# A change to a kernel

A Trainium2 kernel in raw Bass. Each change is traced through the code before it is run; then its result is given, and at the end why.

## The inputs

From the reference program:

~~~python
kernel_name = 'mk_conv_preact_d2_conv_nchw256_r2_909901'
_drawn_inputs = setup_inputs
def setup_inputs(seed: int=0):
    np.random.seed(seed)
    _w = jnp.asarray
    def _rec_inputs():
        import jax
        import jax.numpy as jnp
        _gk = jax.random.key(seed)
        x = -0.000125 + 0.9999 * jax.random.normal(jax.random.fold_in(_gk, 1), (2, 128, 128, 128), jnp.float32)
        return x
    x = _rec_inputs()
    def _L0_conv_setup():
        import jax, jax.numpy as jnp
        import numpy as np
        DIM = 128
        NUM_HEADS = 16
        WS = 8
        key = jax.random.key(seed)
        ks = jax.random.split(key, 6)
        B, C, H, W = (2, DIM, 128, 128)
        std = 1.0 / np.sqrt(C)
        x = jax.random.normal(ks[0], (B, C, H, W), dtype=jnp.float32)
        ac_w = jax.random.normal(ks[1], (C,), dtype=jnp.float32) * std
        ac_b = jax.random.normal(ks[2], (C,), dtype=jnp.float32) * 0.01
        qkv_w = jax.random.normal(ks[3], (3 * C, C), dtype=jnp.float32) * std
        proj_w = jax.random.normal(ks[4], (C, C), dtype=jnp.float32) * std
        proj_b = jax.random.normal(ks[5], (C,), dtype=jnp.float32) * 0.01
        return {'x': x, 'ac_w': ac_w, 'ac_b': ac_b, 'qkv_w': qkv_w, 'proj_w': proj_w, 'proj_b': proj_b}
    _L0_conv_all = _L0_conv_setup()
    _L0_conv_in = {k: v for k, v in _L0_conv_all.items() if k in ('ac_w', 'ac_b', 'qkv_w', 'proj_w', 'proj_b')}
    del _L0_conv_all
    def _L1_conv_setup():
        import jax, jax.numpy as jnp
        import numpy as np
        key = jax.random.key(seed)
        k1, k2, k3 = jax.random.split(key, 3)
        B, C, H, Wd = (16, 128, 56, 56)
        inp = jax.random.normal(k1, (B, C, H, Wd), dtype=jnp.float32)
        W = jax.random.normal(k2, (C, C, 3, 3), dtype=jnp.float32) / np.sqrt(C * 9)
        bias = jax.random.uniform(k3, (C, 1, 1), dtype=jnp.float32)
        return {'inp': inp, 'W': W, 'bias': bias}
    _L1_conv_all = _L1_conv_setup()
    _L1_conv_in = {k: v for k, v in _L1_conv_all.items() if k in ('W', 'bias')}
    del _L1_conv_all
    return {'x': x, 'L0_conv_ac_w': _L0_conv_in['ac_w'], 'L0_conv_ac_b': _L0_conv_in['ac_b'], 'L0_conv_qkv_w': _L0_conv_in['qkv_w'], 'L0_conv_proj_w': _L0_conv_in['proj_w'], 'L0_conv_proj_b': _L0_conv_in['proj_b'], 'L1_conv_W': _L1_conv_in['W'], 'L1_conv_bias': _L1_conv_in['bias']}
def setup_inputs(seed=0):
    import zlib
    import numpy as np
    out = dict(_drawn_inputs(seed))
    spreads = {}
    factors = {'L0_conv_ac_b': 40.345, 'L0_conv_proj_b': 5.661}
    for name, (base, spread) in spreads.items():
        noise = np.random.default_rng([zlib.crc32(name.encode()), seed]).standard_normal(out[name].shape)
        drawn = base * np.exp(spread * noise) if base else spread * noise
        out[name] = jnp.asarray(drawn.astype(out[name].dtype))
    for name, factor in factors.items():
        out[name] = (out[name] * factor).astype(out[name].dtype)
    return out
~~~

## The kernel

This version passes the check below. Parts that the changes do not touch are left out, as marked.

~~~python
from contextlib import ExitStack
import concourse.bass as bass
from concourse import mybir
F32 = mybir.dt.float32
F16 = mybir.dt.float16
ALU = mybir.AluOpType
ACT = mybir.ActivationFunctionType
AX = mybir.AxisListType
P = 128
BATCH = 2
C = 128
SIDE = 128
PIX = SIDE * SIDE
HEADS, HD, WS = 16, 8, 8
WIN = WS * WS
GROUPS, GC = 32, 4
EPS = 1e-5
UW = 8
UT = UW * WIN
UCOL = UW * WS
ACROSS = SIDE // UCOL
UNITS = PIX // UT
HR, HG, HJ = 2, 4, 2
# ... lines 24 to 26 left out
ROWS = HJ * HD * PARTS
HROWS = HD * PARTS
HP = HEADS // 2
VC = 4 * HD
HALF = 256
BUFS = 3
# ... lines 33 to 35 left out
PAIR_MAX = 4096.0
# ... lines 37 to 39 left out
CROWS = 8
CUNITS = SIDE // CROWS
XROWS = CROWS + 1
RING = 2 * CROWS + 2
OUTS = 2
WIDE = SIDE + 2
TAPS = 9
PLANES = 4
# ... lines 48 to 55 stand in the diff
    stackd = nc.dram_tensor("stack_scratch", [BUFS, 2, P, PARTS, UT], F16, kind="Internal").ap()
    ctx = ExitStack()
    with ctx:
        def sb(name, shape, dt=F32):
            return ctx.enter_context(nc.sbuf_tensor(name, shape, dt))
        img = sb("img", [P, SIDE, SIDE])
        k_pl = sb("k_pl", [P, BUFS, HG, UT], F16)
        q_bd = sb("q_bd", [P, BUFS, HR, HG, HJ, UT], F16)
        v_ext = sb("v_ext", [P, BUFS, UW, HP // HJ, HJ + 1, VC // 2])
# ... lines 65 to 69 left out
        pw = sb("pw", [P, P])
        c_hi = sb("c_hi", [P, MATS, P], F16)
        c_lo = sb("c_lo", [P, MATS, P], F16)
        adds = sb("adds", [P, HJ, VC])
        ident = sb("ident", [P, P])
        share = sb("share", [P, P])
        vecs = sb("vecs", [P, 4])
        st = sb("st", [P, UNITS, 6])
# ... lines 78 to 81 left out
        ws = sb("ws", [P, 9])
# ... lines 83 to 87 left out
        def part(at, n):
            return work[:, at:at + n]
        probs = [part(2048 * h, 2048).rearrange("p (s t) -> p s t", s=2) for h in range(2)]
        guess = [part(4096 + HALF * h, HALF) for h in range(2)]
        o_n = part(4608, 512)
        res = part(5120, 512)
        quot = [part(5632 + 2 * HALF * h, 2 * HALF) for h in range(2)]
        scaled = [quot[h][:, 0:HALF] for h in range(2)]
        near = [quot[h][:, HALF:2 * HALF] for h in range(2)]
        ahead = [part(6656 + e * 1024, 1024) for e in range(2)]
        cx = part(8960, XROWS * WIDE).rearrange("p (r c) -> p r c", r=XROWS)
        plane = [part(i * XROWS * (SIDE // 2), XROWS * (SIDE // 2)).rearrange("p (r c) -> p r c", r=XROWS) for i in range(PLANES)]
# ... lines 100 to 111 stand in the diff
        M_B = PV_B + 1
        NORM, SIDE_NORM, SIDE_SC = 0, ST_B, 12
        names = {}
        def sem(name, per=1):
            s = ctx.enter_context(nc.semaphore(name))
            names[name] = (s, per)
            return s
        aff_done = sem("aff_done"); gpre_done = sem("gpre_done"); g32_done = sem("g32_done")
        g_hi_done = sem("g_hi_done"); g_lo_done = sem("g_lo_done")
        q_done = sem("q_done"); k_done = sem("k_done"); v_done = sem("v_done")
        q_hi_done = sem("q_hi_done"); q_lo_done = sem("q_lo_done")
        k_hi_done = sem("k_hi_done"); k_lo_done = sem("k_lo_done")
        v_out = sem("v_out", 4)
        q_sent = sem("q_sent", 32); k_sent = sem("k_sent", 32)
        q_in = sem("q_in", 64); k_in = sem("k_in", 32)
        s_done = sem("s_done", 4); max_done = sem("max_done", 4)
        mt_done = sem("mt_done"); m_hi_done = sem("m_hi_done"); m_lo_done = sem("m_lo_done")
# ... lines 129 to 151 stand in the diff
            eng.wait_ge(s, unit * per + (AHEAD * per + (per if k is None else k)))
        def pixels(u):
            return (u // ACROSS) * WS, (u % ACROSS) * UCOL
# ... lines 155 to 165 left out
        def iterations(b, one, late=None, at=0):
            for i in range(0 if b else -FIRST, UNITS + LAST):
                if i == at and late:
                    late()
                def live(lead):
                    d = i + lead
                    return 0 <= d < (UNITS if b or i >= UNITS else BATCH * UNITS)
                one(i, (i + b * UNITS) % BUFS, live)
# ... lines 174 to 178 left out
        def ring_rows(t):
            at = CROWS * (t % 2)
# ... lines 181 to 185 left out
        def outputs(buf, s):
            return buf.rearrange("p r (c e) -> p (r c) e", e=2)[:, :, s]
        def halves(buf):
            return buf.rearrange("p r (c e) -> p e (r c)", e=2)
        def v_heads(c, e):
            return ps[64 * e:64 * e + 64, GA, :].rearrange("p (a c k j d) -> p a c k j d", a=PAIRS, c=2, j=HJ, d=HD)[:, :, c, :, :, :]
        def v_columns(c, e, buf):
            return v_ext[64 * c:64 * c + 64, buf, e:UW:2, :, 0:HJ + 1:HJ, HD * c:HD * c + HD]
        A_SLOPE, A_OFF, A_MEAN, C_SLOPE, C_OFF, C_MINUS = 0, 1, 2, 3, 4, 5
# ... lines 195 to 211 stand in the diff
                    after(sp, lo, d)
                    to = stackd[md, which]
                    sp.dma_start(to[:, 0:2, :], qk[:, 2 * which:2 * which + 2, :]).then_inc(sent, 16)
                    sp.dma_start(to[:, 2, :], qk[:, 1 + which, :]).then_inc(sent, 16)
                def queries_in(d, md):
# ... lines 217 to 220 left out
                    for r in range(HR):
                        for j in range(HJ):
                            at = 64 * r + HROWS * j
# ... lines 224 to 231 left out
                def maxima(d, md):
                    after(sp, m_lo_done, d)
                    after(sp, st_done, d - BUFS)
                    for r in range(HR):
                        for k in range(2):
                            at = 64 * r + ROWS + k
                            sp.dma_start(q_bd[at:at + 1, md, r, :, :, :].rearrange("o g j (a t) -> o (g j a) t", a=PAIRS),
                                         m_pair[32 * r:32 * r + 32, k, :]).then_inc(m_in, 16)
                def one(i, m, live):
# ... lines 241 to 257 left out
                def side_load(k):
                    after(sp, side_done, k - 2)
                    row = side_strip(k) * CROWS
                    sp.dma_start(ahead[k % 2].rearrange("p (r c) -> p r c", r=CROWS),
                                 x[1, :, row:row + CROWS, :]).then_inc(side_in[k % 2], 16)
                def refill(t):
                    after(sp, out_done[t % 2], t // 2)
                    after(sp, next_in, t - 1)
                    sp.dma_start(img[:, t * CROWS:t * CROWS + CROWS, :],
                                 x[1, :, t * CROWS:t * CROWS + CROWS, :]).then_inc(next_in, 16)
# ... lines 268 to 270 left out
                else:
                    onward(UNITS - 1, lambda lead: True)
                iterations(b, one, late=(lambda: refill(CUNITS - 1)) if b else None, at=2)
# ... lines 274 to 280 stand in the diff
                        refill(t - 1)
                conv_units(conv_one)
            for e in range(2):
                after(sp, out_done[e], BATCH * CUNITS // 2 - 1)
        @block.gpsimd
        def _(pool):
            g = nc.gpsimd
            g.memset(ident[:, :], 0.0).then_inc(pool_set, 1)
# ... lines 289 to 295 left out
            g.affine_select(out=ident[:, :], in_=ident[:, :], compare_op=ALU.not_equal, fill=1.0,
                            base=0, pattern=[[-1, P]], channel_multiplier=1).then_inc(pool_set, 1)
            pool.wait_ge(pool_set, 5)
            sv = share[:, :].rearrange("p (a c) -> p a c", c=GC)
            g.affine_select(out=sv, in_=sv, compare_op=ALU.is_ge, fill=0.0,
                            base=0, pattern=[[-GC, GROUPS], [0, GC]], channel_multiplier=1).then_inc(pool_set, 1)
            pool.wait_ge(pool_set, 6)
            g.affine_select(out=sv, in_=sv, compare_op=ALU.is_ge, fill=0.0,
# ... lines 304 to 312 stand in the diff
            g.memset(adds[:, :, :], 0.0).then_inc(pool_set, 1)
            pool.wait_ge(pool_set, 11)
            for j in range(HJ):
                for c in range(2):
                    at = 2 * HD * j + HD * c
                    g.memset(adds[64 * c:64 * c + 64, j, at:at + HD], 1.0).then_inc(pool_set, 1)
                    pool.wait_ge(pool_set, 12 + 2 * j + c)
            for b in range(BATCH):
                def quotient(d, h):
                    after(pool, quot_out, d, h + 1)
                    after(pool, proj_done, d - 1)
                    g.tensor_scalar(near[h], near[h], -2.0, None, ALU.add).then_inc(less_done, 1)
                    after(pool, less_done, d, h + 1)
                    g.tensor_tensor(o_n[:, HALF * h:HALF * h + HALF], near[h], scaled[h], ALU.mult).then_inc(o_done, 1)
                def weak_part(d):
                    after(pool, g_hi_done, d)
# ... lines 329 to 339 stand in the diff
                        g.tensor_tensor(here, here, res.rearrange("p (r c) -> p r c", r=WS), ALU.add).then_inc(x1_done, 1)
                    if live(-1):
                        quotient(n - 1, 0)
                iterations(b, one)
                def residual(t, n):
                    c = c_out[n % OUTS].rearrange("p r (c e) -> p (r c) e", e=2)
                    x1 = img[:, t * CROWS:t * CROWS + CROWS, :].rearrange("p r (c e) -> p (r c) e", e=2)
                    after(pool, sums_out, n)
                    if t + 3 < CUNITS:
                        after(pool, planes_done, n + 3, 2)
                    g.tensor_tensor(x1[:, :, 0], c[:, :, 0], x1[:, :, 0], ALU.add).then_inc(cadd_done, 1)
                    if t + 3 < CUNITS:
                        after(pool, planes_done, n + 3, 4)
                    g.tensor_tensor(x1[:, :, 1], x1[:, :, 1], c[:, :, 1], ALU.subtract).then_inc(cadd_done, 1)
# ... lines 354 to 360 stand in the diff
            a = nc.scalar
            for n in COUNTED:
                s, per = names[n]
                act.sem_inc(s, AHEAD * per)
            act.preload_act_table_set("natural_log_exp_and_others")
            def root(k, column, bank):
                act.wait_ge(gvar_done, k + 1)
                a.activation(sc[:, column + 5:column + 6], ps[:, bank + 1, 0:1], ACT.Ln, bias=ws[:, R_EPS:R_EPS + 1]).then_inc(log_done, 1)
                act.wait_ge(log_done, k + 1)
                a.activation(sc[:, column + 6:column + 7], sc[:, column + 5:column + 6], ACT.Exp, scale=-0.5).then_inc(root_done, 1)
            act.wait_ge(pe_step, 3)
# ... lines 372 to 377 stand in the diff
                def exps(d, p):
                    h = p // 2
                    after(act, st_done, d, p + 1)
                    after(act, pv_done, d - 1, 2 * h + 2)
                    a.activation(probs[h][:, p % 2, :], ps[:, ST_B:ST_B + 2, :].rearrange("p w t -> p (w t)"), ACT.Exp,
                                 scale=ws[:, R_EXP:R_EXP + 1]).then_inc(exp_done, 1)
# ... lines 384 to 397 left out
                def strong_queries(d):
                    after(act, q_done, d)
                    after(act, q_sent, d - 1)
                    a.copy(qk[:, 1, :], ps[:, GA, :]).then_inc(q_hi_done, 1)
                def value_copies(d):
                    if d == 0:
                        act.wait_ge(pool_set, 10)
                    after(act, v_done, d)
# ... lines 406 to 422 stand in the diff
                                     ps[:, GB, :].rearrange("p (n y x) -> p n y x", y=WS, n=UW), ACT.Identity,
                                     scale=ws[:, R_RES:R_RES + 1], bias=vecs[:, 2:3]).then_inc(res_done, 1)
# ... lines 425 to 436 left out
                    if live(1):
                        after(act, mt_done, n + 1)
                        after(act, m_in, n)
                        a.mul(m_pair[:, 0, :], ps[0:PAIRS * HEADS, M_B, 0:P], 1.0 / PAIR_MAX).then_inc(m_hi_done, 1)
                    if live(3):
                        strong_queries(n + 3)
# ... lines 443 to 455 stand in the diff
                    def normed(t, n):
                        after(act, planes_done, n - 1)
                        last = XROWS - (1 if t == CUNITS - 1 else 0)
                        r = slice(new_rows(t).start, last)
                        a.activation(cx[:, r, 1:1 + SIDE], img[:, t * CROWS + r.start:t * CROWS + r.stop, :],
                                     ACT.Identity, scale=cf[:, C_SLOPE:C_SLOPE + 1], bias=cf[:, C_OFF:C_OFF + 1]).then_inc(cx_done, 1)
# ... lines 462 to 485 left out
        def _(dve):
            v = nc.vector
            chain = [0]
            def link(ins):
# ... lines 490 to 502 stand in the diff
            for col, src, f in ((S_QKV, ws[:, 6:7], QKV_SCALE), (S_CONV, ws[:, 7:8], CONV_SCALE),
                                (R_QKV, am[:, 6:7], 1.0 / QKV_SCALE), (R_CONV, am[:, 7:8], 1.0 / CONV_SCALE)):
                link(v.tensor_scalar(ws[:, col:col + 1], src, f, None, ALU.mult))
            link(v.tensor_scalar(ws[:, 5:6], ws[:, R_QKV:R_QKV + 1], HD ** -0.5, None, ALU.mult))
            link(v.tensor_tensor(ws[:, R_EXP:R_EXP + 1], ws[:, 5:6], ws[:, R_QKV:R_QKV + 1], ALU.mult))
            link(v.tensor_scalar(ws[:, R_RES:R_RES + 1], ws[:, R_QKV:R_QKV + 1], -1.0, None, ALU.mult))
            v.tensor_scalar(raw_qkv, raw_qkv, ws[:, S_QKV:S_QKV + 1], None, ALU.mult).then_inc(scaled_done, 1)
# ... lines 510 to 535 stand in the diff
            def spread(k, column, bank):
                mean, var, gm, dev, t0 = (sc[:, column + j:column + j + 1] for j in (0, 1, 2, 3, 7))
                dve.wait_ge(gmean_done, k + 1)
                link(v.tensor_tensor(t0, mean, ps[:, bank, 0:1], ALU.subtract))
                v.scalar_tensor_tensor(out=dev, in0=t0, scalar=t0, in1=var, op0=ALU.mult, op1=ALU.add).then_inc(dev_done, 1)
# ... lines 541 to 549 left out
            def affine(k, column, gv):
                gm, r, t0, t1 = (sc[:, column + j:column + j + 1] for j in (2, 9, 7, 8))
                slope_of(k, column, gv, r)
                link(v.tensor_tensor(t0, r, vecs[:, 0:1], ALU.mult))
                v.tensor_copy(cf[:, A_MEAN:A_MEAN + 1], gm).then_inc(coef_ready, 1)
                link(v.scalar_tensor_tensor(out=t1, in0=t0, scalar=gm, in1=vecs[:, 1:2], op0=ALU.mult, op1=ALU.subtract))
                v.tensor_tensor(cf[:, A_SLOPE:A_SLOPE + 1], t0, r, ALU.mult).then_inc(coef_ready, 1)
                v.tensor_scalar(cf[:, A_OFF:A_OFF + 1], t1, r, -1.0, ALU.mult, ALU.mult).then_inc(coef_ready, 1)
# ... lines 558 to 564 stand in the diff
                def image_part(d):
                    row, col = pixels(d % UNITS)
                    if UNITS <= d < SEAM_G:
                        return ahead[row // CROWS].rearrange("p (r c) -> p r c", r=CROWS)[:, :, col:col + UCOL]
                    return img[:, row:row + WS, col:col + UCOL]
# ... lines 570 to 585 left out
                def weak_queries(d):
                    after(dve, q_hi_done, d)
                    v.tensor_tensor(qk[:, 0, :], ps[:, GA, :], qk[:, 1, :], ALU.subtract).then_inc(q_lo_done, 1)
                def weak_keys(d):
                    after(dve, k_hi_done, d)
                    v.tensor_tensor(qk[:, 3, :], ps[:, GB, :], qk[:, 2, :], ALU.subtract).then_inc(k_lo_done, 1)
                def scale(d, h):
                    after(dve, guess_done, d, h + 1)
# ... lines 594 to 599 stand in the diff
                def row_max(d, p):
                    after(dve, s_done, d, p + 1)
                    if p == 0:
                        after(dve, mt_done, d - 1)
                    v.tensor_reduce(m_all[:, 0, :, p],
                                    ps[:, S_B:S_B + 2, :].rearrange("p r (a k) -> p (r a) k", k=WIN), AX.X,
# ... lines 606 to 619 stand in the diff
                        row_max(n + 1, 3)
                    if n == SIDE_T:
                        dve.wait_ge(log_done, 2)
                        link(v.tensor_copy(sc[:, SIDE_SC + 4:SIDE_SC + 5], ps[:, SIDE_NORM + 1, 0:1]))
                        v.tensor_copy(sc[:, SIDE_SC + 3:SIDE_SC + 4], sc[:, SIDE_SC + 4:SIDE_SC + 5]).then_inc(side_read, 1)
                    if live(5) and n + 5 != SEAM_G:
                        multiplied(n + 5)
                    if live(1):
                        after(dve, m_hi_done, n + 1)
                        v.scalar_tensor_tensor(out=m_pair[:, 1, :], in0=ps[0:PAIRS * HEADS, M_B, 0:P], scalar=1.0 / PAIR_MAX,
                                               in1=m_pair[:, 0, :], op0=ALU.mult, op1=ALU.subtract).then_inc(m_lo_done, 1)
                    if live(3):
                        weak_queries(n + 3)
                        weak_keys(n + 3)
# ... lines 634 to 639 stand in the diff
                                   img[:, bass.ds(row, WS), bass.ds(col, UCOL)]).then_inc(bn_done, 1)
                    if live(5) and n + 5 != SEAM_G:
                        clamped(n + 5)
                    if live(0):
                        scale(n, 0)
# ... lines 645 to 649 left out
                    if n == SIDE_T - 1:
                        after(dve, side_done, CUNITS - 1)
                        gather(SIDE_SC, side_st)
# ... lines 653 to 659 stand in the diff
                gm = spread(2 + b, 0, NORM)
                slope_of(2 + b, 0, ps[:, NORM + 1, 0:1], slope)
                v.tensor_scalar(cf[:, C_OFF:C_OFF + 1], gm, slope, -1.0, ALU.mult, ALU.mult).then_inc(coef_ready, 1)
# ... lines 663 to 666 left out
                dve.wait_ge(pads_zero, 4 * b + 3)
                def ends(n):
# ... lines 669 to 680 stand in the diff
                    ends(n)
                    middle_sums(n)
                def conv_one(t, top, bottom):
                    n = t + b * CUNITS
# ... lines 685 to 697 left out
                    def carry(n):
                        after(dve, conv_done, n - 1)
                        after(dve, x_lo_done, n)
                        flat = x_both.rearrange("p k i r c -> p (k i) (r c)")
                        w = SIDE // 2
                        v.tensor_copy(flat[:, :, 0:2 * w], flat[:, :, (RING - 2) * w:RING * w]).then_inc(carried, 1)
                    more = b + 1 < BATCH
# ... lines 705 to 723 left out
                    if not top:
                        middle_sums(n - 1)
                    if not bottom:
                        low(2, t + 1, n + 1)
# ... lines 728 to 733 stand in the diff
                        clamped(SEAM_G)
                conv_units(conv_one)
        @block.tensor
        def _(pe):
            t_ = nc.tensor
            pe.wait_ge(pool_set, 7)
            pe.wait_ge(amax_done, 2)
            t_.transpose(ps[0:2, 0, 0:P], am[:, 0:2], ident[:, :]).then_inc(pe_step, 1)
            pe.wait_ge(diag_done, 1)
            t_.matmul(ps[:, 0, 0:2], ones[:, :], am[0:2, 4:6], start=True, stop=True).then_inc(pe_step, 1)
            pe.wait_ge(scaled_done, 1)
            for k in range(3):
                mm = t_.transpose(ps[:, 0, k * P:(k + 1) * P], raw_qkv[:, k, :], ident[:, :])
# ... lines 747 to 760 stand in the diff
            def norm_variance(k, column=0, bank=NORM):
                pe.wait_ge(dev_done, k + 1)
                t_.matmul(ps[:, bank + 1, 0:1], share[:, :], sc[:, column + 3:column + 4], start=True, stop=True).then_inc(gvar_done, 1)
            def three(o, lhs_hi, lhs_lo, rhs_hi, rhs_lo, first=True, last=True):
                t_.matmul(o, lhs_hi, rhs_hi, start=first, stop=False)
# ... lines 766 to 777 left out
            for b in range(BATCH):
# ... lines 779 to 781 left out
                def v_rows(md):
                    r_hi, r_lo = (r[:, 2, :].rearrange("p (k c x) -> p c k x", c=2, x=HJ * HD) for r in (w_hi, w_lo))
                    for a in range(PAIRS):
                        tok = slice(a * P, a * P + P)
                        l_hi, l_lo = g_hi[:, md, tok], g_lo[:, md, tok]
                        for k, (lhs, rhs) in enumerate(((l_hi, r_hi), (l_lo, r_hi), (l_hi, r_lo))):
                            mm = t_.matmul(ps[:, GA, tok], lhs, rhs, start=(k == 0), stop=(k == 2))
                    mm.then_inc(v_done, 1)
                def scores(d, md, p):
# ... lines 791 to 796 left out
                    for g in range(HG):
                        for j in range(HJ):
                            for w in range(EACH):
                                tok = slice((EACH * p + w) * WIN, (EACH * p + w + 1) * WIN)
                                at = g * P + j * WIN
                                for r in range(HR):
                                    rows = slice(64 * r, 64 * r + ROWS)
                                    mm = t_.matmul(ps[64 * w:64 * w + 64, S_B + r, at:at + WIN],
# ... lines 805 to 807 left out
                def scores_t(d, md, p):
# ... lines 809 to 811 left out
                    for w in range(EACH):
                        tok = slice((EACH * p + w) * WIN, (EACH * p + w + 1) * WIN)
                        for g in range(HG):
                            a, c = g // 2, g % 2
                            mm = t_.matmul(ps[64 * c:64 * c + 64, ST_B + w, a * 256:a * 256 + 256],
# ... lines 817 to 819 left out
                def weigh(d, md, p):
# ... lines 821 to 827 left out
                    for w in range(EACH):
                        at = (p % 2) * P + w * WIN
                        for j in range(HJ):
                            for k, col in strips:
                                col += 512 * w + WIN * j
                                mm = t_.matmul(ps[32 * k:32 * k + 32, PV_B + h, at:at + WIN],
# ... lines 834 to 836 left out
                    if p % 2:
                        for j in range(HJ):
                            for k, col in strips:
                                col += WIN * j
                                mm = t_.matmul(ps[32 * k:32 * k + 32, PV_B + h, HALF:2 * HALF], adds[:, j, :], sums_of(h, col),
# ... lines 842 to 845 left out
                def one(i, m, live):
# ... lines 847 to 910 left out
                    if i == UNITS:
                        after(pe, q_lo_done, min(n - 1 + LAST, BATCH * UNITS - 1))
                        late_spin(12)
                    if live(-1):
                        if live(3):
# ... lines 916 to 926 stand in the diff
                late_spin(18)
                def conv_one(t, top, bottom):
# ... lines 929 to 934 stand in the diff
                        after(pe, (ends_out, base_out, sums_out, ends_out)[i], n - 2)
                        for k in range(ROW_TAPS):
                            q = i * ROW_TAPS + k
                            rows = slice(CROWS * (t % 2) + k, CROWS * (t % 2) + k + CROWS)
                            mm = three(ps[:, bank, :], c_hi[:, q, :], c_lo[:, q, :], x_hi[:, i, rows, :], x_lo[:, i, rows, :],
                                       first=(k == 0), last=(k == ROW_TAPS - 1))
                        mm.then_inc(conv_done, 1)
# ... lines 942 to 961 left out
~~~

## The check

Each version is built for the chip and then run in the instruction-level simulator with its race detector on. The run must end, and the outputs must be finite and agree with the reference within bounds. A version can fail by a data race, a semaphore race, a deadlock, NaN or inf, wrong values, a read of memory that it has not written, or a refusal by the build. The simulator fills memory that was never written with NaN and refuses most reads of bytes that still belong to an earlier tile. The race detector takes semaphore waits and drains, with what follows from them, as order. Queue order serves between TensorE's matmuls and transposes, except in the row-tile case below; on another engine it does not order a compute instruction's write after an earlier compute instruction's read, whatever the distance. It also counts as data races, when nothing orders them, two engines on one PSUM bank and 32-partition quadrant, reads included; two matmuls from different row tiles of one tiling mode into one bank and quadrant; and two Pool instructions in which different Q7 cores both read or both write the same 16 partitions, the cores being counted from each operand's start partition. A wait on an engine's compute instruction covers its earlier compute instructions. Most reads of SBUF or PSUM bytes last written under another tensor's name are refused, padding included.

## Change 1, to the kernel above

~~~diff
--- before.py
+++ after.py
@@ -48,8 +48,8 @@
 ROW_TAPS = 3
 MATS = PLANES * ROW_TAPS
 LOADS = 8
+EARLY = 2
 AHEAD = 8
-W_AT = -4
 SEAM_G = UNITS + 4
 SIDE_T = 26
 def build(nc, x, ac_w, ac_b, qkv_w, proj_w, proj_b, conv_w, conv_b, out):
@@ -100,12 +100,15 @@
         x_both = part(2304, PLANES * RING * (SIDE // 2)).bitcast(F16).rearrange("p (k i r c) -> p k i r c", k=2, i=PLANES, r=RING)
         x_hi, x_lo = x_both[:, 0, :, :, :], x_both[:, 1, :, :, :]
         c_out = [part(6912 + i * 1024, 1024).rearrange("p (r c) -> p r c", r=CROWS) for i in range(OUTS)]
+        c_last = v_ext[:, :, :, :, :, :].rearrange("p b n k s y -> p (b n k s y)")[:, 0:1024].rearrange("p (r c) -> p r c", r=CROWS)
+        def result(n):
+            return c_last if n == BATCH * CUNITS - 1 else c_out[n % OUTS]
         raw_qkv = part(0, 384).rearrange("p (t c) -> p t c", t=3)
         raw_proj = part(384, 128)
         raw_conv = part(2048, C * TAPS).rearrange("p (i k) -> p i k", k=TAPS)
         mixed = part(3200, 2 * ROW_TAPS * C).rearrange("p (m k i) -> p m k i", m=2, k=ROW_TAPS)
-        outer = part(5632, ROW_TAPS * C).rearrange("p (k i) -> p k i", k=ROW_TAPS)
-        middle = part(6016, ROW_TAPS * C).rearrange("p (k i) -> p k i", k=ROW_TAPS)
+        halved = part(4608, C * TAPS).rearrange("p (i k) -> p i k", k=TAPS)
+        outer = part(5760, ROW_TAPS * C).rearrange("p (k i) -> p k i", k=ROW_TAPS)
         ones = work[0:2, 512:512 + P]
         ps = ctx.enter_context(nc.psum_tensor("ps", [P, 8, 512], F32))
         S_B, ST_B, PV_B, GA, GB = 0, 2, 4, 6, 7
@@ -129,23 +132,23 @@
         m_in = sem("m_in", 64)
         st_done = sem("st_done", 4); exp_done = sem("exp_done", 4); pv_done = sem("pv_done", 4)
         ln_done = sem("ln_done", 2); guess_done = sem("guess_done", 2)
-        quot_out = sem("quot_out", 2); less_done = sem("less_done", 2); o_done = sem("o_done", 2)
+        quot_out = sem("quot_out", 2); less_done = sem("less_done", 2); o_done = sem("o_done", 2); last_o_done = sem("last_o_done")
         proj_done = sem("proj_done"); res_done = sem("res_done"); x1_done = sem("x1_done")
         bn_done = sem("bn_done")
         cx_done = sem("cx_done"); planes_done = sem("planes_done", PLANES)
         x_hi_done = sem("x_hi_done", PLANES); x_lo_done = sem("x_lo_done", PLANES); carried = sem("carried")
         conv_done = sem("conv_done", PLANES); base_out = sem("base_out", 2); ends_out = sem("ends_out"); sums_out = sem("sums_out")
-        cadd_done = sem("cadd_done", 2)
+        cadd_done = sem("cadd_done", 2); last_added = sem("last_added", 2)
         out_done = [sem(f"out_done{e}", 16) for e in range(2)]; next_in = sem("next_in", 16); side_in = [sem(f"side_in{e}", 16) for e in range(2)]; side_done = sem("side_done", 2)
         w_in = sem("w_in"); x_in = [sem(f"x_in{i}") for i in range(LOADS)]
         pool_set = sem("pool_set"); pe_step = sem("pe_step"); act_step = sem("act_step")
         dve_step = sem("dve_step"); coef_ready = sem("coef_ready"); pads_zero = sem("pads_zero")
         aggr_done = sem("aggr_done"); gmean_done = sem("gmean_done"); dev_done = sem("dev_done")
         gvar_done = sem("gvar_done"); log_done = sem("log_done"); root_done = sem("root_done"); side_read = sem("side_read")
-        amax_done = sem("amax_done"); diag_done = sem("diag_done"); scaled_done = sem("scaled_done"); mixed_done = sem("mixed_done"); weights_done = sem("weights_done")
+        amax_done = sem("amax_done"); diag_done = sem("diag_done"); scaled_done = sem("scaled_done"); halved_done = sem("halved_done"); outer_done = sem("outer_done"); mixed_done = sem("mixed_done"); weights_done = sem("weights_done")
         COUNTED = [n for n in names if n not in (
             "w_in pool_set pe_step act_step dve_step coef_ready pads_zero "
-            "amax_done diag_done scaled_done aggr_done gmean_done dev_done gvar_done log_done root_done side_read weights_done mixed_done".split()) and not n.startswith("x_in")]
+            "amax_done diag_done scaled_done halved_done outer_done aggr_done gmean_done dev_done gvar_done log_done root_done side_read weights_done mixed_done".split()) and not n.startswith("x_in")]
         def after(eng, s, unit, k=None):
             name = next(n for n, (h, _) in names.items() if h is s)
             per = names[name][1]
@@ -195,17 +198,21 @@
         S_QKV, S_CONV, R_QKV, R_CONV, R_EXP, R_RES, R_MINUS, R_EPS = 0, 1, 2, 3, 4, 5, 6, 8
         @block.sync
         def _(sp):
+            rows = SIDE // LOADS
+            def image_load(i):
+                sp.dma_start(img[:, rows * i:rows * i + rows, :], x[0, :, rows * i:rows * i + rows, :]).then_inc(x_in[i], 16)
+            for i in range(EARLY):
+                image_load(i)
             sp.dma_start(raw_qkv, qkv_w.rearrange("(t d) c -> d t c", t=3)).then_inc(w_in, 16)
+            sp.dma_start(raw_conv, conv_w.rearrange("o i h w -> o i (h w)")).then_inc(w_in, 16)
             for c in range(2):
                 sp.dma_start(raw_proj.rearrange("o (a j c d) -> o a j c d", j=HJ, c=2, d=HD)[:, :, :, c, :],
                              proj_w.rearrange("o (a c j d) -> o a c j d", c=2, j=HJ, d=HD)[:, :, c, :, :]).then_inc(w_in, 16)
-            sp.dma_start(raw_conv, conv_w.rearrange("o i h w -> o i (h w)")).then_inc(w_in, 16)
             for i, v in enumerate((ac_w, ac_b, proj_b)):
                 sp.dma_start(vecs[:, i:i + 1], v.rearrange("(c a) -> c a", a=1)).then_inc(w_in, 16)
             sp.dma_start(vecs[:, 3:4], conv_b.rearrange("c a b -> c (a b)")).then_inc(w_in, 16)
-            rows = SIDE // LOADS
-            for i in range(LOADS):
-                sp.dma_start(img[:, rows * i:rows * i + rows, :], x[0, :, rows * i:rows * i + rows, :]).then_inc(x_in[i], 16)
+            for i in range(EARLY, LOADS):
+                image_load(i)
             sp.wait_ge(pool_set, 9)
             for b in range(BATCH):
                 def write(which, d, md, lo, sent):
@@ -274,7 +281,10 @@
                 def conv_one(t, top, bottom):
                     n = t + b * CUNITS
                     more = b + 1 < BATCH
-                    after(sp, cadd_done, n)
+                    if n == BATCH * CUNITS - 1:
+                        after(sp, last_added, 0)
+                    else:
+                        after(sp, cadd_done, n)
                     after(sp, out_done[n % 2], n // 2 - 1)
                     sp.dma_start(out[b, :, t * CROWS:t * CROWS + CROWS, :], img[:, t * CROWS:t * CROWS + CROWS, :]).then_inc(out_done[n % 2], 16)
                     if more and t:
@@ -304,9 +314,15 @@
                             base=GC - 1, pattern=[[GC, GROUPS], [0, GC]], channel_multiplier=-1).then_inc(pool_set, 1)
             pool.wait_ge(pool_set, 7)
             pool.wait_ge(scaled_done, 1)
+            g.memset(k_pl[:, :, :, :], -PAIR_MAX).then_inc(pool_set, 1)
+            pool.wait_ge(pool_set, 8)
+            taps = [halved[:, :, k:TAPS:3].rearrange("p i k -> p k i") for k in range(3)]
+            pool.wait_ge(halved_done, 2)
+            g.tensor_tensor(outer, taps[0], taps[2], ALU.add).then_inc(outer_done, 1)
+            pool.wait_ge(outer_done, 1)
+            for e, op in enumerate((ALU.add, ALU.subtract)):
+                g.tensor_tensor(mixed[:, e, :, :], outer, taps[1], op).then_inc(mixed_done, 1)
             g.memset(q_bd[:, :, :, :, :, :].bitcast(F32), 0.0).then_inc(pool_set, 1)
-            pool.wait_ge(pool_set, 8)
-            g.memset(k_pl[:, :, :, :], -PAIR_MAX).then_inc(pool_set, 1)
             pool.wait_ge(pool_set, 9)
             g.memset(v_ext[:, :, :, :, :, :], 0.0).then_inc(pool_set, 1)
             pool.wait_ge(pool_set, 10)
@@ -329,11 +345,16 @@
                     g.tensor_tensor(g_lo[:, slot(d), :], gated[:, 1, :], g_hi[:, slot(d), :], ALU.subtract).then_inc(g_lo_done, 1)
                 def one(i, m, live):
                     n = i + b * UNITS
-                    if live(-2):
+                    if live(-2) and i - 2 != UNITS - 1:
                         quotient(n - 2, 1)
+                    elif live(-2):
+                        pool.sem_inc(less_done, 1)
                     if live(3) and n + 3 != SEAM_G - 1:
                         weak_part(n + 3)
-                    if live(-3):
+                    if live(-3) and i - 3 == UNITS - 1:
+                        after(pool, proj_done, n - 3)
+                        pool.sem_inc(o_done, 1)
+                    elif live(-3):
                         row, col = pixels(i - 3)
                         here = img[:, bass.ds(row, WS), bass.ds(col, UCOL)]
                         after(pool, res_done, n - 3)
@@ -354,7 +375,8 @@
                 def conv_one(t, top, bottom):
                     if top and b + 1 < BATCH:
                         weak_part(SEAM_G - 1)
-                    residual(t, t + b * CUNITS)
+                    if b + 1 < BATCH or not bottom:
+                        residual(t, t + b * CUNITS)
                 conv_units(conv_one)
         @block.scalar
         def _(act):
@@ -372,6 +394,13 @@
             a.copy(w_hi[:, :, :], ps[:, 0, 0:3 * P].rearrange("p (t d) -> p t d", t=3)).then_inc(act_step, 1)
             act.wait_ge(pe_step, 4)
             a.copy(pw[:, :], ps[:, 1, 0:P]).then_inc(act_step, 1)
+            act.wait_ge(scaled_done, 1)
+            a.activation(raw_conv, raw_conv, ACT.Identity, scale=ws[:, S_CONV:S_CONV + 1]).then_inc(halved_done, 1)
+            act.wait_ge(halved_done, 1)
+            a.mul(halved, raw_conv, 0.5).then_inc(halved_done, 1)
+            for j in range(MATS // 4):
+                act.wait_ge(pe_step, 5 + j)
+                a.copy(c_hi[:, 4 * j:4 * j + 4, :], ps[:, 2 + j, :].rearrange("p (t d) -> p t d", d=P)).then_inc(act_step, 1)
             for b in range(BATCH):
                 if b == 0:
                     root(0, 0, NORM)
@@ -406,17 +435,18 @@
                     after(act, pv_done, d - BUFS)
                     for c, e in ((0, 0), (0, 1), (1, 0), (1, 1)):
                         a.copy(v_columns(c, e, slot(d)), v_heads(c, e)).then_inc(v_out, 1)
-                def strong_weights():
-                    for j in range(MATS // 4):
-                        act.wait_ge(pe_step, 5 + j)
-                        a.copy(c_hi[:, 4 * j:4 * j + 4, :], ps[:, 2 + j, :].rearrange("p (t d) -> p t d", d=P)).then_inc(act_step, 1)
                 def one(i, m, live):
                     n = i + b * UNITS
                     if live(-1):
                         exps(n - 1, 3)
                     if live(4):
                         strong_part(n + 4)
-                    if live(-2):
+                    if live(-2) and i - 2 == UNITS - 1:
+                        row, col = pixels(UNITS - 1)
+                        here = img[:, row:row + WS, col:col + UCOL]
+                        after(act, gpre_done, n - 2)
+                        a.activation(here, here, ACT.Identity, bias=vecs[:, 2:3]).then_inc(res_done, 1)
+                    elif live(-2):
                         after(act, proj_done, n - 2)
                         after(act, x1_done, n - 3)
                         a.activation(res.rearrange("p (y n x) -> p n y x", y=WS, n=UW),
@@ -443,13 +473,14 @@
                     if live(0):
                         exps(n, 2)
                         guesses(n, 0)
-                iterations(b, one, late=None if b else strong_weights, at=W_AT + 2)
+                iterations(b, one)
                 root(2 + b, 0, NORM)
                 def bases(n):
                     after(act, conv_done, n, 2)
-                    after(act, cadd_done, n - OUTS)
+                    if n < BATCH * CUNITS - 1:
+                        after(act, cadd_done, n - OUTS)
                     for e, (col, bias) in enumerate(((R_CONV, vecs[:, 3:4]), (R_MINUS, cf[:, C_MINUS:C_MINUS + 1]))):
-                        a.activation(outputs(c_out[n % OUTS], e), ps[:, PLANES * (n % 2) + 1, :], ACT.Identity,
+                        a.activation(outputs(result(n), e), ps[:, PLANES * (n % 2) + 1, :], ACT.Identity,
                                      scale=ws[:, col:col + 1], bias=bias).then_inc(base_out, 1)
                 def conv_one(t, top, bottom):
                     n = t + b * CUNITS
@@ -490,13 +521,21 @@
                 chain[0] += 1
                 ins.then_inc(dve_step, 1)
                 dve.wait_ge(dve_step, chain[0])
+            flat = img[:, :, :].rearrange("p r c -> p (r c)")
+            def first_statistics(i):
+                dve.wait_ge(x_in[i * LOADS // UNITS], 16)
+                return v.bn_stats(st[:, i, :], flat[:, i * UT:(i + 1) * UT])
+            for i in range(EARLY * UNITS // LOADS):
+                first_statistics(i)
             dve.wait_ge(w_in, 16 * 8)
             v.tensor_reduce(am[:, 0:1], raw_qkv, AX.XY, ALU.max, apply_absolute_value=True).then_inc(amax_done, 1)
             v.tensor_reduce(am[:, 1:2], raw_conv, AX.XY, ALU.max, apply_absolute_value=True).then_inc(amax_done, 1)
+            first_statistics(EARLY * UNITS // LOADS)
             dve.wait_ge(pe_step, 1)
             link(v.tensor_reduce(am[0:2, 2:3], ps[0:2, 0, 0:P], AX.X, ALU.max))
             dve.wait_ge(pool_set, 5)
             v.tensor_scalar(am[0:2, 4:6], ident[0:2, 0:2], am[0:2, 2:3], None, ALU.mult).then_inc(diag_done, 1)
+            first_statistics(EARLY * UNITS // LOADS + 1)
             dve.wait_ge(pe_step, 2)
             link(v.tensor_scalar(am[:, 6:8], ps[:, 0, 0:2], TINY, None, ALU.max))
             link(v.reciprocal(ws[:, 6:8], am[:, 6:8]))
@@ -510,26 +549,15 @@
             v.memset(ws[:, R_EPS:R_EPS + 1], EPS)
             v.tensor_scalar(cf[:, C_MINUS:C_MINUS + 1], vecs[:, 3:4], -1.0, None, ALU.mult)
             link(v.tensor_scalar(ws[:, R_MINUS:R_MINUS + 1], ws[:, R_CONV:R_CONV + 1], -1.0, None, ALU.mult))
-            def weights():
-                taps = [raw_conv[:, :, k:TAPS:3].rearrange("p i k -> p k i") for k in range(3)]
-                link(v.tensor_scalar(raw_conv, raw_conv, ws[:, S_CONV:S_CONV + 1], None, ALU.mult))
-                v.tensor_scalar(middle, taps[1], 0.5, None, ALU.mult)
-                link(v.tensor_tensor(outer, taps[0], taps[2], ALU.add))
-                for e, op in enumerate((ALU.add, ALU.subtract)):
-                    v.scalar_tensor_tensor(out=mixed[:, e, :, :], in0=outer, scalar=0.5, in1=middle, op0=ALU.mult,
-                                           op1=op).then_inc(mixed_done, 1)
-            def weak_weights():
-                for j in range(MATS // 4):
-                    dve.wait_ge(act_step, 3 + j)
-                    v.tensor_tensor(c_lo[:, 4 * j:4 * j + 4, :], ps[:, 2 + j, :].rearrange("p (t d) -> p t d", d=P),
-                                    c_hi[:, 4 * j:4 * j + 4, :], ALU.subtract).then_inc(weights_done, 1)
-            flat = img[:, :, :].rearrange("p r c -> p (r c)")
-            for i in range(UNITS):
-                if i == 2:
+            def weak_weights(j):
+                dve.wait_ge(act_step, 3 + j)
+                v.tensor_tensor(c_lo[:, 4 * j:4 * j + 4, :], ps[:, 2 + j, :].rearrange("p (t d) -> p t d", d=P),
+                                c_hi[:, 4 * j:4 * j + 4, :], ALU.subtract).then_inc(weights_done, 1)
+            for i in range(EARLY * UNITS // LOADS + 2, UNITS):
+                if i == EARLY * UNITS // LOADS + 4:
                     dve.wait_ge(act_step, 1)
                     link(v.tensor_tensor(w_lo[:, :, :], ps[:, 0, 0:3 * P].rearrange("p (t d) -> p t d", d=P), w_hi[:, :, :], ALU.subtract))
-                dve.wait_ge(x_in[i * LOADS // UNITS], 16)
-                stats = v.bn_stats(st[:, i, :], flat[:, i * UT:(i + 1) * UT])
+                stats = first_statistics(i)
             link(stats)
             def gather(column, stats):
                 v.bn_aggr(sc[:, column:column + 2], stats[:, :, :].rearrange("p u s -> p (u s)")).then_inc(aggr_done, 1)
@@ -558,7 +586,10 @@
             for b in range(BATCH):
                 if b == 0:
                     gather(0, st)
+                    weak_weights(0)
                     spread(0, 0, NORM)
+                    weak_weights(1)
+                    weak_weights(2)
                     affine(0, 0, ps[:, NORM + 1, 0:1])
                     dve.wait_ge(coef_ready, 3)
                 pixel_order = gated[:, 0, :].rearrange("p (y c) -> p y c", y=WS)
@@ -594,6 +625,18 @@
                     after(dve, o_done, d - 1, h + 1)
                     v.tensor_tensor(quot[h].rearrange("p (s t) -> p s t", s=2), ps[:, PV_B + h, :].rearrange("p (s t) -> p s t", s=2),
                                     guess[h].unsqueeze(1).broadcast_to([P, 2, HALF]), ALU.mult).then_inc(quot_out, 1)
+                def last_quotient(d):
+                    after(dve, proj_done, d - 1)
+                    after(dve, quot_out, d)
+                    link(v.tensor_scalar(near[1], near[1], -2.0, None, ALU.add))
+                    v.tensor_tensor(o_n[:, HALF:2 * HALF], near[1], scaled[1], ALU.mult).then_inc(last_o_done, 1)
+                def last_residual(d):
+                    row, col = pixels(UNITS - 1)
+                    here = img[:, row:row + WS, col:col + UCOL]
+                    after(dve, res_done, d)
+                    after(dve, proj_done, d)
+                    v.scalar_tensor_tensor(out=here, in0=ps[:, GB, :].rearrange("p (y c) -> p y c", y=WS),
+                                           scalar=ws[:, R_RES:R_RES + 1], in1=here, op0=ALU.mult, op1=ALU.add).then_inc(x1_done, 1)
                 def side_half(k):
                     after(dve, side_in[(k // 2) % 2], k // 4)
                     v.bn_stats(side_st[:, k, :], ahead[(k // 2) % 2][:, 512 * (k % 2):512 * (k % 2) + 512]).then_inc(side_done, 1)
@@ -606,14 +649,14 @@
                                     ALU.max).then_inc(max_done, 1)
                 def one(i, m, live):
                     n = i + b * UNITS
-                    if b == 0 and i == W_AT + 3:
-                        weak_weights()
                     if live(5) and n + 5 != SEAM_G:
                         sloped(n + 5)
                     if live(1):
                         row_max(n + 1, 2)
                     if live(-1):
                         scale(n - 1, 1)
+                        if i - 1 == UNITS - 1:
+                            last_quotient(n - 1)
                     if n == SIDE_T:
                         spread(1, SIDE_SC, SIDE_NORM)
                     if live(1):
@@ -634,6 +677,8 @@
                     if live(2):
                         row_max(n + 2, 0)
                     if live(-3):
+                        if i - 3 == UNITS - 1:
+                            last_residual(n - 3)
                         row, col = pixels(i - 3)
                         after(dve, x1_done, n - 3)
                         v.bn_stats(st[:, i - 3, :],
@@ -653,7 +698,7 @@
                     if n == SIDE_T:
                         affine(1, SIDE_SC, sc[:, SIDE_SC + 4:SIDE_SC + 5])
                         dve.wait_ge(coef_ready, 6)
-                iterations(b, one, late=None if b else weights, at=W_AT)
+                iterations(b, one)
                 after(dve, bn_done, (b + 1) * UNITS - 1)
                 slope = cf[:, C_SLOPE:C_SLOPE + 1]
                 gather(0, st)
@@ -669,12 +714,12 @@
                     bank = PLANES * (n % 2)
                     after(dve, base_out, n)
                     after(dve, conv_done, n)
-                    c = halves(c_out[n % OUTS])
+                    c = halves(result(n))
                     v.scalar_tensor_tensor(out=c, in0=ps[:, bank:bank + PLANES:PLANES - 1, :], scalar=ws[:, R_CONV:R_CONV + 1], in1=c,
                                            op0=ALU.mult, op1=ALU.add).then_inc(ends_out, 1)
                 def middle_sums(n):
                     after(dve, ends_out, n)
-                    c = halves(c_out[n % OUTS])
+                    c = halves(result(n))
                     v.scalar_tensor_tensor(out=c, in0=ps[:, PLANES * (n % 2) + 2, :].unsqueeze(1).broadcast_to([P, 2, 512]),
                                            scalar=ws[:, R_CONV:R_CONV + 1], in1=c, op0=ALU.mult, op1=ALU.add).then_inc(sums_out, 1)
                 def sums(n):
@@ -728,6 +773,12 @@
                         low(3, t + 1, n + 1)
                     if bottom:
                         sums(n)
+                        if not more:
+                            after(dve, sums_out, n)
+                            c = result(n).rearrange("p r (c e) -> p r c e", e=2)
+                            x1 = img[:, t * CROWS:t * CROWS + CROWS, :].rearrange("p r (c e) -> p r c e", e=2)
+                            for e, op in enumerate((ALU.add, ALU.subtract)):
+                                v.tensor_tensor(x1[:, :, :, e], x1[:, :, :, e], c[:, :, :, e], op).then_inc(last_added, 1)
                     if more and t == 8:
                         sloped(SEAM_G)
                         multiplied(SEAM_G)
@@ -747,14 +798,13 @@
             mm.then_inc(pe_step, 1)
             mm = t_.transpose(ps[:, 1, 0:P], raw_proj, ident[:, :])
             mm.then_inc(pe_step, 1)
-            def turned_weights():
-                pe.wait_ge(mixed_done, 2)
-                for q in range(MATS):
-                    i, k = divmod(q, ROW_TAPS)
-                    src = mixed[:, i - 1, k, :] if i in (1, 2) else raw_conv[:, :, 3 * k + (0 if i == 0 else 2)]
-                    mm = t_.transpose(ps[:, 2 + q // 4, (q % 4) * P:(q % 4 + 1) * P], src, ident[:, :])
-                    if q % 4 == 3:
-                        mm.then_inc(pe_step, 1)
+            pe.wait_ge(mixed_done, 2)
+            for q in range(MATS):
+                i, k = divmod(q, ROW_TAPS)
+                src = mixed[:, i - 1, k, :] if i in (1, 2) else raw_conv[:, :, 3 * k + (0 if i == 0 else 2)]
+                mm = t_.transpose(ps[:, 2 + q // 4, (q % 4) * P:(q % 4 + 1) * P], src, ident[:, :])
+                if q % 4 == 3:
+                    mm.then_inc(pe_step, 1)
             def norm_mean(k, column=0, bank=NORM):
                 pe.wait_ge(aggr_done, k + 1)
                 t_.matmul(ps[:, bank, 0:1], share[:, :], sc[:, column:column + 1], start=True, stop=True).then_inc(gmean_done, 1)
@@ -916,11 +966,21 @@
                             after(pe, k_lo_done, n + 3)
                         else:
                             after(pe, res_done, n - 2)
-                        after(pe, o_done, n - 1)
-                        t_.matmul(ps[:, GB, :], pw[:, :], o_n, start=True, stop=True).then_inc(proj_done, 1)
+                        if i == UNITS:
+                            for h in range(2):
+                                if h == 0:
+                                    after(pe, o_done, n - 1, 1)
+                                else:
+                                    after(pe, last_o_done, b)
+                                to = ps[:, GB, :].rearrange("p (y n x) -> p n y x", y=WS, n=UW)[:, UW // 2 * h:UW // 2 * h + UW // 2]
+                                mm = t_.matmul(to, pw[:, :], o_n[:, HALF * h:HALF * h + HALF], start=True, stop=True)
+                            mm.then_inc(proj_done, 1)
+                        else:
+                            after(pe, o_done, n - 1)
+                            t_.matmul(ps[:, GB, :], pw[:, :], o_n, start=True, stop=True).then_inc(proj_done, 1)
                     if live(2):
                         scores(n + 2, (m + 2) % BUFS, 1)
-                iterations(b, one, late=None if b else turned_weights, at=W_AT + 2)
+                iterations(b, one)
                 late_spin(16)
                 norm_mean(2 + b)
                 norm_variance(2 + b)
@@ -929,6 +989,19 @@
                     n = t + b * CUNITS
                     for i in range(PLANES):
                         bank = PLANES * (n % 2) + i
+                        if top:
+                            after(pe, x_hi_done, n, i + 1)
+                            after(pe, (ends_out, base_out, sums_out, ends_out)[i], n - 2)
+                            for k in range(2 * ROW_TAPS):
+                                c = (c_hi, c_lo)[k // ROW_TAPS]
+                                t_.matmul(ps[:, bank, :], c[:, i * ROW_TAPS + k % ROW_TAPS, :],
+                                          x_hi[:, i, k % ROW_TAPS:k % ROW_TAPS + CROWS, :], start=(k == 0), stop=False)
+                            after(pe, x_lo_done, n, i + 1)
+                            for k in range(ROW_TAPS):
+                                mm = t_.matmul(ps[:, bank, :], c_hi[:, i * ROW_TAPS + k, :], x_lo[:, i, k:k + CROWS, :],
+                                               start=False, stop=(k == ROW_TAPS - 1))
+                            mm.then_inc(conv_done, 1)
+                            continue
                         after(pe, x_lo_done, n, i + 1)
                         if i == 0 and t and t % 2 == 0:
                             after(pe, carried, carries(b, t - 1))
~~~

### Trace

1. Hunks in order.
 - Constants: `EARLY = 2` added, `W_AT` gone.
 - Views: `c_last` over `v_ext`, `halved` at work 4608..5760, `outer` at 5760..6144, `middle` gone.
 - Semaphores: `last_o_done`, `last_added` (counted); `halved_done`, `outer_done` (not counted).
 - SP: two image loads first, conv weights earlier, last output gated by `last_added`.
 - Pool: `k_pl` memset first, then `outer`, `mixed`, then `q_bd`; the last unit's half 1 and residual become `sem_inc`; last conv residual skipped.
 - ACT: scales `raw_conv`, makes `halved`, copies `c_hi` early; last unit's bias added in place in `img`; `bases` uses `result`.
 - DVE: early statistics, `weak_weights(j)` in the prologue, `last_quotient`, `last_residual`, last adds.
 - PE: weight transposes in the prologue (banks 2..4), split last projection in bank 7, top conv unit reordered.

2. Prologue loads. The weight DMAs number 1+1+2+3+1 = 8, as `wait_ge(w_in, 16 * 8)` needs. UNITS is 32, so the early loop does units 0..7 on `x_in[0]` and `x_in[1]`; units 8 and 9 wait on `x_in[2]`; the last loop runs 10..31, with `w_lo` at 12. Every `st` slot is written once, and `link(stats)` precedes `gather`. SP issues all these loads without a wait, so DVE cannot block it.

3. Weights chain. Could ACT scale `raw_conv` while DVE reduces it? `act.wait_ge(scaled_done, 1)` follows the DVE reduction and the linked `S_CONV` write. `halved` follows `halved_done` 1; Pool waits for 2, then `outer_done` 1, and writes 0.5(t0+t2) ± 0.5 t1, the former values. PE reads `mixed` and scaled `raw_conv` after `mixed_done` 2. Ranges 2048..3200, 3200..3968, 4608..5760 and 5760..6144 are disjoint, and `ones` ends at 640.

4. Counts. `pool_set`: `k_pl` gives 8, `q_bd` 9, `v_ext` 10; SP's wait for 9 covers both planes. `pe_step`: 4 after the projection transpose, then 5, 6, 7 at q = 3, 7, 11. `act_step`: 2 after `pw`, then 3, 4, 5, matched by `3 + j`. No cycle: DVE `scaled_done`, ACT, Pool, PE, ACT, DVE each need only earlier work; PE norms come after the transposes, and `root` after the copies.

5. PSUM. Banks 2, 3, 4 are each copied after their fourth transpose, and DVE subtracts after ACT's copy. Does PE overwrite bank 1 while ACT still copies `pw`? `norm_variance` waits for `dev_done`, and DVE passed `act_step` 3 first, which covers that copy. Bank 0 was read by DVE under a `link` before `aggr_done`. Later writes to banks 2..4 need DVE results issued after all three `weak_weights`.

6. Last quotient, d = 31, i = 32. `scale(31, 1)` makes `quot_out` complete; `last_quotient` waits for it and for `proj_done` 30, so `o_n` half 1 is free. The in-place step is linked, then `last_o_done` rises once per batch; PE waits for unit b, i.e. 8+b+1. Pool's half 0 is awaited with `after(pe, o_done, n - 1, 1)`. Could DVE's next `scale(32, 1)` overwrite `quot[1]` under its own unfinished read? It waits for `o_done(31, 2)`, raised by Pool after `proj_done` 31, which follows `last_o_done`. The order is closed.

7. `sem_inc` runs on the sequencer, and a trailing sequencer operation does not signal completion of engine work (the Trainium skill, "PSUM — Partial Sum Buffer"). For `less_done`, Pool had already waited for the half 0 increment. For `o_done`, `after(pool, proj_done, n - 3)` implies PE saw half 0. Totals stay 2 per unit, and each `sem_inc` follows the half 0 increment, so neither wait can be met by the wrong increment.

8. Split projection. `to` takes windows 4h..4h+3 of a (y n x) view: strides 8, 64, 1, 256 elements against 256 `o_n` columns in n, y, x order. `weigh` puts windows 0..3 in half 0. The second `start=True` clears bits, not the first half's data, and neither half accumulates. Differing shapes already occur in the conv, flat output against rows by columns. PE then signals on the second, in-order matmul.

9. Last residual. ACT adds `vecs[:, 2:3]` after `gpre_done` 31; DVE then adds `R_RES` times bank 7 after `res_done` and `proj_done`. The sum equals the old one. Which instruction raises `gpre_done` is left out; A_SLOPE, A_OFF and A_MEAN fit (x − mean)·affine in `multiplied`, the last image reader. Is bank 7 rewritten under DVE's read? The next printed PE writes, norm banks 0 and 1 and then conv, need `aggr_done`, issued after this residual. The bank of `late_spin` is left out. `x1_done` for 30 was awaited by DVE before it raises 31, so the two engines' increments are ordered.

10. Conv top unit. Rows are k..k+7 for t = 0, equal to the former slice. The nine products per bank are the same, with one start and one stop. Does the earlier wait lose the zero row or `c_lo`? `c_lo` was written in the DVE prologue, which PE has waited past many times. The pad writer is left out; a high copy needs planes from DVE, issued after `dve.wait_ge(pads_zero, 4 * b + 3)`. Attention's reads of banks 0..3 precede the coefficients and planes.

11. Last conv unit, n = 31. `v_ext` holds 3·8·4·3·16 = 4608 fp32, so 1024 fit, and it is one tensor name. PE's last reads of it precede `conv_done`, which ACT awaits. `ends`, `middle_sums` and the adds wait on `base_out`, `ends_out` and `sums_out`. ACT's read of those `img` rows preceded `cx_done`, used by DVE's planes. Add for e = 0 and subtract for e = 1 match Pool's. SP waits for 16+2, exactly two increments. The skipped `cadd_done` 31 has no other printed waiter.

12. No printed line yields a fault. The riskiest access is the top conv's read of `x_hi` after `x_hi_done` alone, resting on planes that follow DVE's pad wait; next is DVE's read of bank 7, closed by `aggr_done` coming after it. The forecast is a pass, with some doubt left to the unseen pad and spin lines.

Verdict before the run: it passes the check (chance of passing: 80 in 100).

### Result

The version passed the check.

## Why change 1 passed

A near version failed with a semaphore race:

~~~text
SemaphoreRace: DVE (I-9473) increments semaphore 145:cadd_done from 78 to 79 and is not ordered after SP (I-1901)'s wait for it >= 76, which can be met by Pool (I-2979) (incremented it to 75), Pool (I-2980) (incremented it to 76) and also by Pool (I-2979) (incremented it to 75) and this update: on hardware the wait may pass after either.
~~~

From that version to this one:

~~~diff
--- before.py
+++ after.py
@@ -139,5 +139,5 @@
         x_hi_done = sem("x_hi_done", PLANES); x_lo_done = sem("x_lo_done", PLANES); carried = sem("carried")
         conv_done = sem("conv_done", PLANES); base_out = sem("base_out", 2); ends_out = sem("ends_out"); sums_out = sem("sums_out")
-        cadd_done = sem("cadd_done", 2)
+        cadd_done = sem("cadd_done", 2); last_added = sem("last_added", 2)
         out_done = [sem(f"out_done{e}", 16) for e in range(2)]; next_in = sem("next_in", 16); side_in = [sem(f"side_in{e}", 16) for e in range(2)]; side_done = sem("side_done", 2)
         w_in = sem("w_in"); x_in = [sem(f"x_in{i}") for i in range(LOADS)]
@@ -282,5 +282,8 @@
                     n = t + b * CUNITS
                     more = b + 1 < BATCH
-                    after(sp, cadd_done, n)
+                    if n == BATCH * CUNITS - 1:
+                        after(sp, last_added, 0)
+                    else:
+                        after(sp, cadd_done, n)
                     after(sp, out_done[n % 2], n // 2 - 1)
                     sp.dma_start(out[b, :, t * CROWS:t * CROWS + CROWS, :], img[:, t * CROWS:t * CROWS + CROWS, :]).then_inc(out_done[n % 2], 16)
@@ -776,5 +779,5 @@
                             x1 = img[:, t * CROWS:t * CROWS + CROWS, :].rearrange("p r (c e) -> p r c e", e=2)
                             for e, op in enumerate((ALU.add, ALU.subtract)):
-                                v.tensor_tensor(x1[:, :, :, e], x1[:, :, :, e], c[:, :, :, e], op).then_inc(cadd_done, 1)
+                                v.tensor_tensor(x1[:, :, :, e], x1[:, :, :, e], c[:, :, :, e], op).then_inc(last_added, 1)
                     if more and t == 8:
                         sloped(SEAM_G)
~~~

The easiest place to break is the final addition, which moves from Pool to DVE while Pool may still be adding earlier units. In the near version DVE raised `cadd_done`, the semaphore Pool raises for every other unit. With 8·2 = 16 ahead and 2 per unit, SP's wait for 76 is unit 29 (16 + 58 + 2), and DVE's step from 78 to 79 is the first add of unit 31.

Nothing printed makes DVE's add follow Pool's unit 29. ACT's `bases` for unit 30 waits only for unit 28, value 74, and for unit 31 it skips the `cadd_done` wait because `result(n)` is `c_last`. So Pool could have reached 75 when DVE increments. SP's wait would then pass, and the output DMA could take unit 29's rows before Pool's subtract for the odd columns. The message states that rule: the wait may be met by Pool's 75 and DVE's update.

The passing version gives DVE `.then_inc(last_added, 1)`, and SP takes `after(sp, last_added, 0)` only for n = 31, a wait for 18. `cadd_done` keeps Pool as its only producer after the initial `sem_inc`, and `last_added` has DVE alone.

On a chip. No chip run of this version is shown, and a pass in the simulator leaves that open.

The trace in hindsight. The forecast was right.

Step 11 decided it: SP waits for 16 + 2 and the last adds supply exactly two increments. It did not ask why `cadd_done` could not serve, namely that a second producer could stand in for Pool's pending add, and step 12 ranked other accesses as riskiest. Step 9 did apply that kind of test to `x1_done`, which keeps two producers.

The pass settles, for the simulator only, the doubts about the pad writer (step 10), the `late_spin` bank and the source of `gpre_done` (step 9). Step 11's claim that `cx_done` is used by the planes also rested on left-out lines.

To carry over. When the last unit's work moves to another engine, check whether its increment of the shared counter could meet a wait meant for the old engine's earlier, still pending increments; a separate semaphore closed that here.
